# A change to a kernel

A Trainium2 kernel in Tile. Each change is traced through the code before it is run; then its result is given, and at the end why.

## The reference

~~~python
import numpy as np
import jax
import jax.numpy as jnp
def _softmax(x, axis=-1):
    return jax.nn.softmax(x, axis=axis)
def _gelu(x):
    return jax.nn.gelu(x, approximate=True)
def _silu(x):
    return jax.nn.silu(x)
def _sigmoid(x):
    return jax.nn.sigmoid(x)
def _layernorm(x, axis=-1, eps=1e-05):
    m = jnp.mean(x, axis=axis, keepdims=True)
    v = jnp.var(x, axis=axis, keepdims=True)
    return (x - m) / jnp.sqrt(v + eps)
def _scatter_add(tgt, idx, src, axis=0):
    return tgt.at[idx].add(src)
def _segment_sum(src, seg, n):
    return jax.ops.segment_sum(src, seg, n)
kernel_name = 'mk_gnn_preln_d1_gnn_r8_ce48a6'
def setup_inputs(seed: int=0):
    np.random.seed(seed)
    _w = jnp.asarray
    def _rec_inputs():
        import jax
        import jax.numpy as jnp
        _gk = jax.random.key(seed)
        x = -0.000202 + 1 * jax.random.normal(jax.random.fold_in(_gk, 1), (12500, 128), jnp.float32)
        src = jax.random.randint(jax.random.fold_in(_gk, 2), (400000,), 0, 12500, jnp.int32)
        dst = jax.random.randint(jax.random.fold_in(_gk, 3), (400000,), 0, 12500, jnp.int32)
        _o = jnp.argsort(dst, stable=True)
        src = src[_o]
        dst = dst[_o]
        edge_attr_32 = 0.000196303 + 1.00016 * jax.random.normal(jax.random.fold_in(_gk, 11), (400000, 32), jnp.float32)
        return (x, src, dst, edge_attr_32)
    x, src, dst, edge_attr_32 = _rec_inputs()
    def _L0_gnn_setup():
        import jax, jax.numpy as jnp
        import numpy as np
        N, E = (6250, 100000)
        ND, ED, OD = (128, 32, 128)
        key = jax.random.key(seed)
        ks = jax.random.split(key, 12)
        inp = {'x': jax.random.normal(ks[0], (N, ND), dtype=jnp.float32), 'ei': jax.random.randint(ks[1], (2, E), 0, N, dtype=jnp.int64), 'ea': jax.random.normal(ks[2], (E, ED), dtype=jnp.float32), 'w1': jax.random.normal(ks[3], (2 * ND + ED, OD), dtype=jnp.float32) / np.sqrt(2 * ND + ED), 'b1': jnp.zeros((OD,), dtype=jnp.float32), 'w2': jax.random.normal(ks[4], (OD, OD), dtype=jnp.float32) / np.sqrt(OD), 'b2': jnp.zeros((OD,), dtype=jnp.float32), 'w_ih': jax.random.normal(ks[5], (OD, 3 * ND), dtype=jnp.float32) / np.sqrt(OD), 'b_ih': jnp.zeros((3 * ND,), dtype=jnp.float32), 'w_hh': jax.random.normal(ks[6], (ND, 3 * ND), dtype=jnp.float32) / np.sqrt(ND), 'b_hh': jnp.zeros((3 * ND,), dtype=jnp.float32)}
        return inp
    _L0_gnn_all = _L0_gnn_setup()
    _L0_gnn_in = {k: v for k, v in _L0_gnn_all.items() if k in ('w1', 'b1', 'w2', 'b2', 'w_ih', 'b_ih', 'w_hh', 'b_hh')}
    del _L0_gnn_all
    return {'x': x, 'src': src, 'dst': dst, 'edge_attr_32': edge_attr_32, 'L0_gnn_w1': _L0_gnn_in['w1'], 'L0_gnn_b1': _L0_gnn_in['b1'], 'L0_gnn_w2': _L0_gnn_in['w2'], 'L0_gnn_b2': _L0_gnn_in['b2'], 'L0_gnn_w_ih': _L0_gnn_in['w_ih'], 'L0_gnn_b_ih': _L0_gnn_in['b_ih'], 'L0_gnn_w_hh': _L0_gnn_in['w_hh'], 'L0_gnn_b_hh': _L0_gnn_in['b_hh']}
def reference(x, src, dst, edge_attr_32, L0_gnn_w1, L0_gnn_b1, L0_gnn_w2, L0_gnn_b2, L0_gnn_w_ih, L0_gnn_b_ih, L0_gnn_w_hh, L0_gnn_b_hh):
    import jax
    import jax.numpy as jnp
    def _L0_gnn_ref(x, ei, ea, w1, b1, w2, b2, w_ih, b_ih, w_hh, b_hh):
        import jax, jax.numpy as jnp
        import numpy as np
        N, E = (6250, 100000)
        ND, ED, OD = (128, 32, 128)
        s, d = (ei[0], ei[1])
        h = jnp.concatenate([x[s], x[d], ea], axis=-1)
        m = jax.nn.relu(h @ w1 + b1) @ w2 + b2
        agg = jax.ops.segment_sum(m, d, num_segments=x.shape[0])
        gi = agg @ w_ih + b_ih
        gh = x @ w_hh + b_hh
        i_r, i_z, i_n = jnp.split(gi, 3, axis=-1)
        h_r, h_z, h_n = jnp.split(gh, 3, axis=-1)
        r = jax.nn.sigmoid(i_r + h_r)
        z = jax.nn.sigmoid(i_z + h_z)
        n = jnp.tanh(i_n + r * h_n)
        return (1.0 - z) * n + z * x
    edge_index = jnp.stack([src, dst])
    h = jnp.maximum(_layernorm(x, axis=-1), 0.0)
    x = x + _L0_gnn_ref(h, edge_index, edge_attr_32, L0_gnn_w1, L0_gnn_b1, L0_gnn_w2, L0_gnn_b2, L0_gnn_w_ih, L0_gnn_b_ih, L0_gnn_w_hh, L0_gnn_b_hh)
    return x
_drawn_inputs = setup_inputs
def setup_inputs(seed=0):
    import zlib
    import numpy as np
    out = dict(_drawn_inputs(seed))
    spreads = {'L0_gnn_b1': (0.0, 0.1),
     'L0_gnn_b2': (0.0, 0.1),
     'L0_gnn_b_ih': (0.0, 0.766),
     'L0_gnn_b_hh': (0.0, 0.8)}
    factors = {}
    for name, (base, spread) in spreads.items():
        noise = np.random.default_rng([zlib.crc32(name.encode()), seed]).standard_normal(out[name].shape)
        drawn = base * np.exp(spread * noise) if base else spread * noise
        out[name] = jnp.asarray(drawn.astype(out[name].dtype))
    for name, factor in factors.items():
        out[name] = (out[name] * factor).astype(out[name].dtype)
    return out
~~~

## The kernel

This version passes the check below.

~~~python
from contextlib import ExitStack
import concourse.bass as bass
import concourse.tile as tile
from concourse import mybir
from concourse._compat import with_exitstack
from concourse.masks import make_identity
F32 = mybir.dt.float32
F16 = mybir.dt.float16
I32 = mybir.dt.int32
U8 = mybir.dt.uint8
BF16 = mybir.dt.bfloat16
ET = mybir.EngineType
AF = mybir.ActivationFunctionType
ALU = mybir.AluOpType
AX = mybir.AxisListType
N, E, D, DE = 12500, 400000, 128, 32
T = E // 128
SUP = 20
GRP = 4
GPS = SUP // GRP
SUP0 = T % SUP
NS = T // SUP + 1
W = 128 - DE
V = 36
LAST = N - W
NT = -(-N // 128)
NFULL = N // 128
BAT = (4,) + (8,) * 11 + (NFULL - 92, 1)
RAW = 20
GBUFS = 19
EARLY = 11
PLACE = 8
LOAD = 32
STEP = {"act": 4, "dve": 4, "sp": 2}
SPREAD = {"act": 30, "dve": 46, "sp": 12}
NR = 12672
H_AT = 16512
SCALE = 16.0
ROW = 512
FREE, HOLD = -1, -2
@with_exitstack
def tile_gnn(ctx: ExitStack, tc: tile.TileContext, x, src, srcT, dstT, eaT, w1, b1, w2T, b2,
             wih, bih, whh, bhh, out):
    nc = tc.nc
    ctx.enter_context(tc.manual_schedule())
    const = ctx.enter_context(tc.tile_pool(name="const", bufs=1))
    hT_all = const.tile([128, N], F32, name="hT_all")
    h_bytes = hT_all.bitcast(U8)
    gp = ctx.enter_context(tc.tile_pool(name="gp", bufs=GBUFS))
    p2 = ctx.enter_context(tc.tile_pool(name="p2", bufs=2))
    p4 = ctx.enter_context(tc.tile_pool(name="p4", bufs=8))
    p3i = ctx.enter_context(tc.tile_pool(name="p3i", bufs=3))
    early = ExitStack()
    ge = early.enter_context(tc.tile_pool(name="ge", bufs=EARLY, side="right"))
    ps2 = ctx.enter_context(tc.tile_pool(name="ps2", bufs=2, space=bass.MemoryType.PSUM))
    ps1 = ctx.enter_context(tc.tile_pool(name="ps1", bufs=1, space=bass.MemoryType.PSUM))
    dram = ctx.enter_context(tc.tile_pool(name="dram", bufs=1, space=bass.MemoryType.DRAM))
    groups = []
    def tiles(k):
        return (0 if k == 0 else SUP0 + (k - 1) * SUP, SUP0 + k * SUP)
    for k in range(NS):
        t, end = tiles(k)
        while t < end:
            n = min(GRP, end - t)
            groups.append((k, t, n))
            t += n
    NG = len(groups)
    first = {}
    last = {}
    for g, (k, t, n) in enumerate(groups):
        first.setdefault(k, g)
        last[k] = g
    JOBS0 = 2 * EARLY + GBUFS
    BEGIN = {"act": JOBS0, "dve": JOBS0, "sp": JOBS0}
    mode, order = {}, {}
    for m, n in SPREAD.items():
        order[m] = []
    for m, n in SPREAD.items():
        lo = BEGIN[m] + 30
        for i in range(n):
            g = lo + int((i + 0.5) * (NG - 4 - lo) / n)
            while g in mode:
                g += 1
            mode[g] = m
            order[m].append(g)
    CH = PLACE * SUP
    src_i = {}
    def indices(c):
        if c * CH < T:
            n = min(CH, T - c * CH)
            src_i[c] = p3i.tile([128, CH], I32, name="src_i")
            nc.sync.dma_start(src_i[c][:, :n], srcT[:, c * CH:c * CH + n])
    indices(0)
    NPL = -(-NS // PLACE)
    dst_i = {}
    def dst_tile(c):
        if c >= NPL:
            return
        t0, t1 = tiles(c * PLACE)[0], tiles(min(NS, (c + 1) * PLACE) - 1)[1]
        dst_i[c] = p3i.tile([128, PLACE * SUP], I32, name="dst_i", bufs=2)
        nc.sync.dma_start(dst_i[c][:, :t1 - t0], dstT[:, t0:t1])
    ident = const.tile([128, 128], F32, name="ident")
    make_identity(nc, ident)
    ident_bf = const.tile([128, 128], BF16, name="ident_bf")
    nc.vector.tensor_copy(ident_bf, ident)
    unscale = const.tile([128, 128], F16, name="unscale")
    nc.vector.tensor_scalar(unscale, ident, 1.0 / SCALE, None, op0=ALU.mult)
    iota = const.tile([128, V], F16, name="iota")
    nc.gpsimd.iota(iota, pattern=[[1, V]], base=0, channel_multiplier=0,
                   allow_small_or_imprecise_dtypes=True)
    A = dram.tile([N, 2 * D], F16, name="A")
    stats = [dram.tile([NT * 128, 1], F32, name=f"stats{i}") for i in range(2)]
    S = dram.tile([NR, D + 1], F32, name="S")
    G = {}
    def early_group(g):
        return g < EARLY or EARLY + GBUFS <= g < 2 * EARLY + GBUFS
    taker, rings = {}, {True: [], False: []}
    for g in range(NG):
        if g not in mode:
            ring = rings[early_group(g)]
            size = EARLY if early_group(g) else GBUFS
            taker[g] = ring[-size] if len(ring) >= size else -1
            ring.append(g)
    def gather(g):
        if g >= NG:
            return
        if g in mode:
            return
        k, t0, n = groups[g]
        pool = ge if early_group(g) else gp
        G[g] = pool.tile([128, GRP, D], F32, name="G")
        table = x if g < RAW else A
        rows = G[g] if g < RAW else G[g].bitcast(F16)
        for j in range(n):
            c, i = divmod(t0 + j, CH)
            nc.gpsimd.indirect_dma_start(
                out=rows[:, j, :], out_offset=None, in_=table,
                in_offset=bass.IndirectOffsetOnAxis(ap=src_i[c][:, i:i + 1], axis=0))
    for g in range(RAW):
        gather(g)
    def sub(k, j):
        shift = max(0, tiles(k)[0] * 128 * N // E - LAST)
        return min(max(j * GRP * 128 * N // E - 8 + shift, 0), W - V)
    offs = const.tile([128, 2, SUP], F32, name="offs")
    OHB = [[const.tile([128, GRP, W], F32, name=f"OH{j}_{i}") for i in range(2)]
           for j in range(GPS)]
    for j in range(GPS):
        for i, k in enumerate((1, NS - 1)):
            nc.vector.memset(offs[:, i, j * GRP:(j + 1) * GRP], float(sub(k, j)))
            nc.vector.memset(OHB[j][i], 0.0)
    w1a = const.tile([128, D], F32, name="w1a")
    nc.scalar.dma_start(w1a, w1[0:128, :])
    eps = const.tile([128, 1], F32, name="eps")
    nc.vector.memset(eps, 1e-5)
    ones = const.tile([1, 128], F32, name="ones")
    nc.vector.memset(ones, 1.0)
    brow = const.tile([33, 512], F32, name="brow")
    nc.vector.memset(brow, 0.0)
    TOT = [const.tile([128, 2 * W], F32, name=f"TOT{i}") for i in range(2)]
    DEG = [const.tile([33, 2 * W], F32, name=f"DEG{i}") for i in range(2)]
    for i in range(2):
        nc.vector.memset(TOT[i], 0.0)
        nc.vector.memset(DEG[i], 0.0)
        nc.vector.memset(DEG[i][32:33, :W], 1.0)
    def bn(pool, xs, P, n):
        b = pool.tile([128, SUP, 6], F32, name="bn")
        mv = pool.tile([128, SUP, 2], F32, name="mv")
        for j in range(n):
            nc.vector.bn_stats(b[:P, j, :], xs(j))
        for j in range(n):
            nc.vector.bn_aggr(mv[:P, j, :], b[:P, j, :])
        return mv
    def bn_sqrt(pool, mv, P, n):
        s = pool.tile([128, SUP], F32, name="s")
        nc.scalar.activation(s[:P, :n], mv[:P, :n, 1], AF.Sqrt, bias=eps[:P, :])
        return mv, s
    def bn_fin(pool, st, mvs, P, n):
        mv, s = mvs
        y = pool.tile([128, SUP], F32, name="y")
        nc.vector.reciprocal(y[:P, :n], s[:P, :n])
        v = pool.tile([128, SUP], F32, name="v")
        nc.vector.tensor_scalar(v[:P, :n], mv[:P, :n, 1], 1e-5, -0.5, op0=ALU.add, op1=ALU.mult)
        nc.vector.tensor_tensor(v[:P, :n], v[:P, :n], y[:P, :n], op=ALU.mult)
        nc.vector.tensor_tensor(v[:P, :n], v[:P, :n], y[:P, :n], op=ALU.mult)
        nc.vector.scalar_tensor_tensor(st[:P, :n, 0], v[:P, :n], 1.5, y[:P, :n],
                                       op0=ALU.add, op1=ALU.mult)
        nc.vector.scalar_tensor_tensor(st[:P, :n, 1], mv[:P, :n, 0], -1.0, st[:P, :n, 0],
                                       op0=ALU.mult, op1=ALU.mult)
    def relu_norm(o, xi, st):
        nc.scalar.activation(o, xi, AF.Relu, bias=st[:, 1:2], scale=st[:, 0:1])
    st_all = const.tile([128, NT, 2], F32, name="st_all")
    nc.vector.memset(st_all[:, NFULL, :], 0.0)
    with tc.tile_pool(name="pp", bufs=3) as pp:
        bats = [(sum(BAT[:b]), n) for b, n in enumerate(BAT)]
        xs = {}
        def PB(b):
            return 128 if bats[b][0] < NFULL else N - NFULL * 128
        def nodes(t, i0, n, P):
            return t[i0 * 128:i0 * 128 + n * P, :].rearrange("(i p) f -> p i f", p=P)
        def load(b):
            if b < len(bats):
                i0, n = bats[b]
                P = PB(b)
                xs[b] = pp.tile([128, 8, D], F32, name="xs", bufs=5)
                nc.sync.dma_start(xs[b][:P, :n, :], nodes(x, i0, n, P))
        mvs, asb = {}, {}
        def stat(b):
            if b < len(bats):
                i0, n = bats[b]
                mvs[b] = bn(pp, lambda j: xs[b][:PB(b), j, :], PB(b), n)
        def sqr(b):
            if b < len(bats):
                mvs[b] = bn_sqrt(pp, mvs[b], PB(b), bats[b][1])
        def fin(b):
            if b < len(bats):
                i0, n = bats[b]
                bn_fin(pp, st_all[:, i0:i0 + n, :], mvs.pop(b), PB(b), n)
        for b in range(5):
            load(b)
        w1b = const.tile([128, D], F32, name="w1b")
        nc.sync.dma_start(w1b, w1[128:256, :])
        wih_s = const.tile([128, 3 * D], F32, name="wih_s")
        nc.sync.dma_start(wih_s, wih)
        whh_s = const.tile([128, 3 * D], F32, name="whh_s")
        nc.sync.dma_start(whh_s, whh)
        w2T_s = const.tile([128, D], F32, name="w2T_s")
        nc.sync.dma_start(w2T_s, w2T)
        b2_s = const.tile([128, 1], F32, name="b2_s")
        nc.sync.dma_start(b2_s, b2.rearrange("(f o) -> f o", o=1))
        rows = const.tile([1, 6 * D + D], F32, name="rows")
        nc.sync.dma_start(rows[:, 0:384], bih.rearrange("(o f) -> o f", o=1))
        nc.sync.dma_start(rows[:, 384:768], bhh.rearrange("(o f) -> o f", o=1))
        nc.sync.dma_start(rows[:, 768:896], b1.rearrange("(o f) -> o f", o=1))
        RW = []
        for i in range(3):
            r = const.tile([128, D], F32, name=f"RW{i}")
            nc.sync.dma_start(r[W:128, :], w1[256:288, :])
            RW.append(r)
        indices(1)
        base_d = const.tile([1, NS - 1], I32, name="base_d")
        nc.sync.dma_start(base_d, dstT[0:1, SUP0::SUP])
        dst_tile(0)
        stat(0)
        sqr(0)
        fin(0)
        stat(1)
        sqr(1)
        chunks = [(b, c) for b, (i0, n) in enumerate(bats) for c in range(0, n, 4)]
        def chunk(q):
            b, c = chunks[q]
            i0, n = bats[b]
            return b, i0, c, min(n, c + 4), PB(b), (i0 + c) * 128
        pts, pas = {}, {}
        NC = len(chunks)
        for q in range(NC + 3):
            if q < NC:
                b, i0, c, e, P, n0 = chunk(q)
                if c == 0:
                    stat(b + 2)
                    fin(b + 1)
            if 1 <= q <= NC:
                b, i0, c, e, P, n0 = chunk(q - 1)
                pts[q - 1] = ps2.tile([128, 512], F32, name="oh")
                for j in range(c, e):
                    nc.tensor.transpose(pts[q - 1][:, (j - c) * P:(j - c + 1) * P],
                                        xs[b][:P, j, :], ident[:P, :P])
                if e == bats[b][1]:
                    load(b + 5)
            if q >= 3:
                b, i0, c, e, P, n0 = chunk(q - 3)
                if c == 0:
                    asb[b] = pp.tile([128, 8, 2 * D], F16, name="asb", bufs=2)
                hi, lo = asb[b][:P, c:e, :D], asb[b][:P, c:e, D:]
                pa = pas.pop(q - 3)[:P, :e - c, :]
                nc.scalar.activation(hi, pa, AF.Copy, scale=SCALE)
            if q < NC:
                b, i0, c, e, P, n0 = chunk(q)
                for j in range(c, e):
                    relu_norm(xs[b][:P, j, :], xs[b][:P, j, :], st_all[:P, i0 + j, :])
                if e == bats[b][1]:
                    sqr(b + 2)
            if 1 <= q <= NC:
                b, i0, c, e, P, n0 = chunk(q - 1)
                copy = nc.scalar.copy if q % 4 == 0 else nc.vector.tensor_copy
                copy(hT_all[:, n0:n0 + (e - c) * P], pts.pop(q - 1)[:, :(e - c) * P])
            if q >= 3:
                b, i0, c, e, P, n0 = chunk(q - 3)
                nc.vector.scalar_tensor_tensor(lo, pa, SCALE, hi, op0=ALU.mult,
                                               op1=ALU.subtract)
                if e == bats[b][1]:
                    nc.sync.dma_start(nodes(A, i0, e, P), asb[b][:P, :e, :])
            if 2 <= q <= NC + 1:
                b, i0, c, e, P, n0 = chunk(q - 2)
                pas[q - 2] = ps2.tile([128, GRP, D], F32, name="pre")
                for j in range(c, e):
                    nc.tensor.matmul(pas[q - 2][:P, j - c, :],
                                     hT_all[:, n0 + (j - c) * P:n0 + (j - c + 1) * P], w1a,
                                     start=True, stop=True)
        pt = ps2.tile([128, 512], F32, name="oh")
        stT = pp.tile([NT, 2, 128], F32, name="stT", bufs=1)
        for i in range(2):
            nc.tensor.transpose(pt[:NT, i * 128:(i + 1) * 128], st_all[:, :, i], ident)
        nc.vector.tensor_copy(stT.rearrange("i c p -> i (c p)"), pt[:NT, :256])
        for i in range(2):
            nc.sync.dma_start(stats[i].rearrange("(i p) o -> i (p o)", p=128), stT[:, i, :])
    p3 = ctx.enter_context(tc.tile_pool(name="p3", bufs=3, reuse_waits="tile"))
    base_f = const.tile([1, NS], F32, name="base_f")
    nc.vector.tensor_copy(base_f[:, 1:], base_d)
    nc.vector.memset(base_f[:, 0:1], 0.0)
    nc.vector.tensor_scalar(base_f, base_f, float(LAST), 0.0, op0=ALU.min, op1=ALU.max)
    base_i = const.tile([1, NS], I32, name="base_i")
    nc.vector.tensor_copy(base_i, base_f)
    base_b = const.tile([128, NS], F32, name="base_b")
    pm = ps1.tile([128, 512], F32, name="misc")
    nc.tensor.matmul(pm[:, :NS], ones, base_f, start=True, stop=True)
    nc.vector.tensor_copy(base_b, pm[:, :NS])
    dloc = const.tile([128, T], F16, name="dloc")
    lim = const.tile([128, 2, NPL], F32, name="lim")
    def place(c):
        if c >= NPL:
            return
        k0, k1 = c * PLACE, min(NS, (c + 1) * PLACE)
        t0, t1 = tiles(k0)[0], tiles(k1 - 1)[1]
        df = p2.tile([128, PLACE * SUP], F32, name="dst_f")
        nc.vector.tensor_copy(df[:, :t1 - t0], dst_i.pop(c)[:, :t1 - t0])
        if k0 == 0:
            nc.vector.tensor_copy(dloc[:, :SUP0], df[:, :SUP0])
        kb = max(k0, 1)
        tb = tiles(kb)[0]
        nc.vector.tensor_tensor(
            dloc[:, tb:t1].rearrange("p (k t) -> p k t", t=SUP),
            df[:, tb - t0:t1 - t0].rearrange("p (k t) -> p k t", t=SUP),
            base_b[:, kb:k1, None].to_broadcast([128, k1 - kb, SUP]), op=ALU.subtract)
        if k0 == 0:
            nc.vector.tensor_tensor(dloc[:, :SUP0], dloc[:, :SUP0], offs[:, 0, :SUP0],
                                    op=ALU.subtract)
        ke = min(k1, NS - 1)
        te = tb + (ke - kb) * SUP
        v = dloc[:, tb:te].rearrange("p (k t) -> p k t", t=SUP)
        nc.vector.tensor_tensor(v, v, offs[:, 0:1, :].to_broadcast([128, ke - kb, SUP]),
                                op=ALU.subtract)
        if ke < k1:
            nc.vector.tensor_tensor(dloc[:, te:t1], dloc[:, te:t1], offs[:, 1, :],
                                    op=ALU.subtract)
        nc.vector.tensor_reduce(lim[:, 0, c:c + 1], dloc[:, t0:t1], AX.X, ALU.max)
        nc.vector.tensor_reduce(lim[:, 1, c:c + 1], dloc[:, t0:t1], AX.X, ALU.min)
    place(0)
    dst_tile(1)
    b1b = const.tile([128, D], F32, name="b1b")
    pm = ps1.tile([128, 512], F32, name="nd")
    nc.tensor.matmul(pm[:, :D], ones, rows[:, 768:896], start=True, stop=True)
    nc.vector.tensor_copy(b1b, pm[:, :D])
    w2ih = const.tile([128, 3 * D], F32, name="w2ih")
    delta_r = const.tile([1, NS - 1], F32, name="delta_r")
    delta_c = const.tile([1, NS - 1], F32, name="delta_c")
    delta_i = const.tile([1, NS - 1], I32, name="delta_i")
    def node_setup():
        nc.vector.tensor_tensor(delta_r, base_f[:, 1:], base_f[:, :-1], op=ALU.subtract)
        nc.vector.tensor_scalar(delta_c, delta_r, float(W), 0.0, op0=ALU.min, op1=ALU.max)
        nc.vector.tensor_copy(delta_i, delta_c)
        pm = ps1.tile([128, 512], F32, name="nd")
        nc.tensor.matmul(pm[:, :384], w2T_s, wih_s, start=True, stop=True)
        nc.vector.tensor_copy(w2ih, pm[:, :384])
        pm = ps1.tile([128, 512], F32, name="misc")
        nc.tensor.matmul(pm[0:1, :384], b2_s, wih_s, start=True, stop=True)
        nc.vector.tensor_copy(brow[0:1, :384], pm[0:1, :384])
        nc.vector.tensor_tensor(rows[:, 0:256], rows[:, 0:256], rows[:, 384:640], op=ALU.add)
        nc.vector.tensor_copy(brow[32:33, 0:384], rows[:, 0:384])
        nc.vector.tensor_copy(brow[32:33, 384:512], rows[:, 640:768])
    flag = const.tile([1, 1], I32, name="flag")
    def check_windows():
        m = const.tile([128, 2], F32, name="lim1")
        nc.vector.tensor_reduce(m[:, 0:1], lim[:, 0, :], AX.X, ALU.max)
        nc.vector.tensor_reduce(m[:, 1:2], lim[:, 1, :], AX.X, ALU.min)
        bad = const.tile([128, 2], F32, name="bad")
        nc.vector.tensor_scalar(bad[:, 0:1], m[:, 0:1], float(V - 1), None, op0=ALU.is_gt)
        nc.vector.tensor_scalar(bad[:, 1:2], m[:, 1:2], 0.0, None, op0=ALU.is_lt)
        one = const.tile([128, 1], F32, name="one")
        nc.vector.tensor_tensor(one, bad[:, 0:1], bad[:, 1:2], op=ALU.max)
        pm = ps1.tile([128, 512], F32, name="misc")
        nc.tensor.transpose(pm[0:1, :128], one, ident)
        f = const.tile([1, 4], F32, name="flags")
        nc.vector.tensor_reduce(f[:, 0:1], pm[0:1, :128], AX.X, ALU.max)
        nc.vector.tensor_tensor(delta_r, delta_r, delta_c, op=ALU.not_equal)
        nc.vector.tensor_reduce(f[:, 1:2], delta_r, AX.X, ALU.max)
        nc.vector.tensor_scalar(f[:, 2:3], base_f[:, NS - 1:NS], float(LAST), None,
                                op0=ALU.not_equal)
        nc.vector.tensor_reduce(f[:, 3:4], f[:, 0:3], AX.X, ALU.max)
        nc.vector.tensor_copy(flag, f[:, 3:4])
    Ls, xw, hT, regs, dcol, OH, RT, HE, SEG = ({} for _ in range(9))
    def fetch(k):
        if k >= NS:
            return
        t0, t1 = tiles(k)
        Ls[k] = p3.tile([128, SUP * 128], F32, name="L", bufs=2)
        nc.sync.dma_start(Ls[k][W:128, :(t1 - t0) * 128], eaT[:, t0 * 128:t1 * 128])
    def fetch_window(k):
        if k >= NS:
            return
        b = nc.sync.value_load(base_i[0:1, k:k + 1], min_val=0, max_val=LAST)
        regs[k] = b
        xw[k] = p4.tile([W, D], F32, name="xw")
        nc.sync.dma_start(xw[k], x[bass.ds(b, W), :])
        dcol[k] = p4.tile([W, GPS], F32, name="dcol")
    def window(k):
        if k >= NS:
            return
        b = nc.scalar.value_load(base_i[0:1, k:k + 1], min_val=0, max_val=LAST)
        hT[k] = p4.tile([128, W], F32, name="hT")
        nc.scalar.copy(hT[k], hT_all[:, bass.ds(b, W)])
        yield
        pm = ps1.tile([128, 512], F32, name="misc")
        nc.tensor.matmul(pm[:W, :D], hT[k], w1b, start=True, stop=True)
        yield
        nc.vector.tensor_tensor(RW[k % 3][:W, :], pm[:W, :D], b1b[:W, :], op=ALU.add)
    def onehot(g):
        if g >= NG:
            return
        k, t0, n = groups[g]
        j = g - first[k]
        o = sub(k, j)
        if o != sub(1, j):
            nc.vector.memset(OHB[j][k % 2], 0.0)
        OH[g] = OHB[j][k % 2]
        nc.vector.tensor_tensor(
            OH[g][:, :n, o:o + V], dloc[:, t0:t0 + n, None].to_broadcast([128, n, V]),
            iota[:, None, :].to_broadcast([128, n, V]), op=ALU.is_equal)
    def raw_h(g):
        if g < RAW:
            for j in range(groups[g][2]):
                relu_norm(G[g][:, j, :], G[g][:, j, :], HE[g][:, j, :])
    def raw_stats(g):
        if g < RAW:
            n = groups[g][2]
            HE[g] = bn_sqrt(p2, bn(p2, lambda j: G[g][:, j, :], 128, n), 128, n)
    def raw_fin(g):
        if g < RAW:
            n = groups[g][2]
            st = p2.tile([128, GRP, 2], F32, name="st_raw", bufs=4)
            bn_fin(p2, st[:, :n, :], HE[g], 128, n)
            HE[g] = st
    PT, PP = {}, {}
    def flip(g):
        if g >= NG:
            return
        k, t0, n = groups[g]
        PT[g] = ps2.tile([128, 512], F32, name="oh")
        for j in range(n):
            nc.tensor.transpose(PT[g].bitcast(BF16)[:W, j * 128:(j + 1) * 128],
                                OH[g].bitcast(BF16)[:, j, 1::2], ident_bf)
    def unflip(g):
        if g >= NG:
            return
        k, t0, n = groups[g]
        c0 = (t0 - tiles(k)[0]) * 128
        nc.scalar.activation(Ls[k][:W, c0:c0 + n * 128], PT.pop(g).bitcast(BF16)[:W, :n * 128], AF.Copy,
                             accum_out=dcol[k][:, g - first[k]:g - first[k] + 1])
        if g < RAW:
            pt = ps1.tile([128, 512], F32, name="misc")
            for j in range(n):
                nc.tensor.transpose(pt[:, j * 128:(j + 1) * 128], G[g][:, j, :], ident)
            hT = p3.tile([128, 512], F32, name="hTe", bufs=2)
            nc.vector.tensor_copy(hT[:, :n * 128], pt[:, :n * 128])
            HE[g] = hT
    def pre(g):
        if g >= NG:
            return
        k, t0, n = groups[g]
        c0 = (t0 - tiles(k)[0]) * 128
        PP[g] = ps2.tile([128, GRP, D], F32, name="pre")
        rows = g not in HE
        if rows:
            parts = G.pop(g).bitcast(F16)
            for i in range(2):
                nc.tensor.matmul(PP[g][:, :n, :], unscale, parts[:, :n, i * D:(i + 1) * D],
                                 start=i == 0, stop=False)
        for j in range(n):
            nc.tensor.matmul(PP[g][:, j, :], Ls[k][:, c0 + j * 128:c0 + (j + 1) * 128],
                             RW[k % 3], start=not rows, stop=rows and j == n - 1)
            if not rows:
                nc.tensor.matmul(PP[g][:, j, :], HE[g][:, j * 128:(j + 1) * 128], w1a,
                                 start=False, stop=True)
    def relu(g):
        if g >= NG:
            return
        n = groups[g][2]
        RT[g] = p3.tile([128, GRP, D], F32, name="R", bufs=3)
        nc.scalar.activation(RT[g][:, :n, :], PP.pop(g)[:, :n, :], AF.Relu)
        G.pop(g, None)
        HE.pop(g, None)
    def seg(g):
        k, t0, n = groups[g]
        if g == first[k]:
            SEG[k] = ps2.tile([128, 512], F32, name="seg")
        for j in range(n):
            o = 0 if g == first[k] and j == 0 else sub(k, g - first[k])
            e = W if g == first[k] and j == 0 else o + V
            nc.tensor.matmul(SEG[k][:, o:e], RT[g][:, j, :], OH[g][:, j, o:e],
                             start=(g == first[k] and j == 0), stop=(g == last[k] and j == n - 1))
        RT.pop(g)
        OH.pop(g)
    def carry(k, pm):
        cur, prv = TOT[k % 2], TOT[(k + 1) % 2]
        dcur, dprv = DEG[k % 2], DEG[(k + 1) % 2]
        if k == 0:
            nc.vector.tensor_copy(cur[:, :W], SEG[k][:, :W])
            nc.vector.tensor_copy(dcur[0:1, :W], pm[0:1, :W])
        else:
            d = nc.vector.value_load(delta_i[0:1, k - 1:k], min_val=0, max_val=W)
            nc.vector.tensor_tensor(cur[:, :W], SEG[k][:, :W], prv[:, bass.ds(d, W)], op=ALU.add)
            nc.vector.tensor_tensor(dcur[0:1, :W], pm[0:1, :W], dprv[0:1, bass.ds(d, W)],
                                    op=ALU.add)
    def gates_mm(pn, S, dg, hT):
        nc.tensor.matmul(pn[:W, :], dg, brow, start=True, stop=False)
        yield
        nc.tensor.matmul(pn[:W, 0:256], hT, whh_s[:, 0:256], start=False, stop=False)
        nc.tensor.matmul(pn[:W, 384:512], hT, whh_s[:, 256:384], start=False, stop=False)
        yield
        nc.tensor.matmul(pn[:W, 0:384], S, w2ih, start=False, stop=True)
    def gates(pn, xi, hT=None, h=None):
        rz = p2.tile([W, 256], F32, name="rz")
        nc.scalar.activation(rz, pn[:W, 0:256], AF.Sigmoid)
        yield 3
        t = p2.tile([W, D], F32, name="t")
        nc.vector.tensor_tensor(t, rz[:, 0:128], pn[:W, 384:512], op=ALU.mult)
        yield 1
        nc.vector.tensor_tensor(t, t, pn[:W, 256:384], op=ALU.add)
        yield 2
        if h is None:
            h = pn[:W, 256:384]
            nc.tensor.transpose(h, hT, ident)
        nn = p2.tile([W, D], F32, name="nn")
        nc.scalar.activation(nn, t, AF.Tanh)
        yield 2
        d = p2.tile([W, D], F32, name="d")
        nc.vector.tensor_tensor(d, h, nn, op=ALU.subtract)
        yield FREE
        o = p2.tile([W, D], F32, name="o")
        nc.vector.tensor_tensor(o, xi, nn, op=ALU.add)
        yield 1
        nc.vector.tensor_tensor(d, d, rz[:, 128:256], op=ALU.mult)
        yield 1
        nc.vector.tensor_tensor(o, o, d, op=ALU.add)
        yield o
    def node(k):
        ng = last[k] - first[k] + 1
        ds1 = p2.tile([W, 1], F32, name="ds1")
        nc.vector.tensor_reduce(ds1, dcol[k][:, :ng], AX.X, ALU.add)
        yield 1
        pn = ps1.tile([128, 512], F32, name="nd")
        nc.tensor.matmul(pn[0:1, :W], ds1, ident[:W, :W], start=True, stop=True)
        yield 2
        carry(k, pn)
        yield 2
        yield HOLD
        pn = ps1.tile([128, 512], F32, name="nd")
        for _ in gates_mm(pn, TOT[k % 2][:, :W], DEG[k % 2][:, :W], hT[k]):
            yield 1
        yield 2
        for o in gates(pn, xw[k], hT=hT[k]):
            yield o if isinstance(o, int) else 0
        yield 8
        nc.sync.dma_start(out[bass.ds(regs[k], W), :], o)
    pj = []
    late = ExitStack()
    by_hand = [g for m in ("sp", "act", "dve") for g in order[m]]
    NJ = len(by_hand)
    NSP = len(order["sp"])
    place_of = const.tile([NJ, 2], F32, name="place_of")
    for i, (to_sp, to_others) in enumerate(((ROW, 4), (0, H_AT))):
        nc.vector.memset(place_of[:, i:i + 1], float(to_others))
        nc.vector.memset(place_of[:NSP, i:i + 1], float(to_sp))
    A_bytes = A.bitcast(U8).rearrange("n f -> (n f)")
    at = const.tile([NJ, GRP * 128], I32, name="at")
    def job_indices(r):
        t0 = groups[by_hand[r]][1]
        nc.sync.dma_start(at[r:r + 1, :], src[t0 * 128:(t0 + GRP) * 128].rearrange(
            "(o e) -> o e", o=1))
    def one_by_one(m, g):
        k, t0, n = groups[g]
        et = {"act": ET.Activation, "dve": ET.DVE, "sp": ET.SP}[m]
        r = by_hand.index(g)
        if m == "sp":
            G[g] = pj[0].tile([128, GRP, D], F32, name="G_sp")
            rows = G[g].bitcast(U8)
        else:
            HE[g] = pj[0].tile([128, GRP * 128], F32, name=f"HE_{m}")
            he = HE[g].bitcast(U8)
        for e0 in range(0, n * 128, LOAD):
            low, high = (0, ROW * (N - 1)) if m == "sp" else (H_AT, H_AT + 4 * (N - 1))
            _, vals = nc.values_load_multi_w_load_instructions(
                at[r:r + 1, e0:e0 + LOAD], engines=[et], min_val=low, max_val=high,
                skip_runtime_bounds_check_because="src holds numbers of nodes")
            for i, v in enumerate(vals):
                e = e0 + i
                if m == "act":
                    nc.scalar.copy(he[:, e * 4:e * 4 + 4], h_bytes[:, bass.ds(v - H_AT, 4)])
                elif m == "dve":
                    nc.vector.tensor_reduce(he[:, e * 4:e * 4 + 4],
                                            h_bytes[:, bass.ds(v - H_AT, 4), None],
                                            AX.X, ALU.max)
                else:
                    nc.sync.dma_start(rows[e % 128:e % 128 + 1, e // 128, :],
                                      A_bytes[bass.ds(v, ROW)].rearrange("(o f) -> o f", o=1))
                if i % STEP[m] == STEP[m] - 1:
                    yield
    jobs = {}
    for m, gl in order.items():
        start = BEGIN[m]
        for g in gl:
            end = g - (8 if m == "sp" else 4)
            jobs.setdefault(start, []).append((m, g, end - start))
            start = end
    live = {}
    PH = 4
    def run_jobs(g, phase):
        if g == JOBS0 and phase == 0:
            early.close()
            pj.append(late.enter_context(tc.tile_pool(name="pj", bufs=2, side="right")))
        if phase == 0:
            for m, q, span in jobs.get(g, ()):
                steps = groups[q][2] * 128 // STEP[m]
                live[m] = [one_by_one(m, q), g, span, steps, 0]
        for m, job in list(live.items()):
            it, start, span, steps, done = job
            want = -(-steps * ((g - start) * PH + phase + 1) // (span * PH))
            while job[4] < want:
                job[4] += 1
                if next(it, "end") == "end":
                    del live[m]
                    break
    asked = [RAW]
    def gathers(g):
        while asked[0] < NG and (asked[0] in mode or taker[asked[0]] < g + 2):
            gather(asked[0])
            asked[0] += 1
    def run(it):
        for _ in it:
            pass
    gathers(0)
    fetch_window(0)
    fetch(0)
    fetch_window(1)
    fetch(1)
    fetch_window(2)
    run(window(0))
    run(window(1))
    for g in range(6):
        if g < 5:
            onehot(g)
        raw_stats(g)
        if g >= 1:
            raw_fin(g - 1)
            raw_h(g - 1)
        if 4 <= g:
            pre(g - 4)
        if 1 <= g < 5:
            flip(g - 1)
        if 2 <= g < 5:
            unflip(g - 2)
    relu(0)
    nodes_left = []
    windows_left = []
    def step_nodes(g):
        late_by = len(nodes_left) - 2
        ahead = 0
        for q in list(nodes_left):
            it, wait, free = q
            if wait == HOLD:
                wait = HOLD if g < RAW - 6 or ahead else 0
            elif wait > 1 and late_by <= 0:
                wait -= 1
            else:
                wait = next(it, None)
                if wait is None:
                    nodes_left.remove(q)
                elif wait == FREE:
                    q[2], wait = True, 0
            q[1] = wait
            if not q[2]:
                ahead += 1
                if wait != HOLD or ahead == 2:
                    break
    for g in range(NG):
        k, t0, n = groups[g]
        j = g - first[k]
        gathers(g)
        if j == 0:
            if k == 1:
                fetch(2)
            fetch_window(k + 3)
            if k:
                windows_left.append(window(k + 1))
                nodes_left.append([node(k - 1), 0, False])
        if j == 3:
            fetch(k + 2)
        if j == 0 and k % PLACE == 1:
            indices(k // PLACE + 2)
        if j == 0 and k % PLACE == 3:
            place(k // PLACE + 1)
            dst_tile(k // PLACE + 2)
        if g == NG - 40:
            check_windows()
        for r in range(3 * g, min(3 * g + 3, NJ)):
            job_indices(r)
        if g == JOBS0 - 2:
            nc.vector.tensor_scalar(at, at, place_of[:, 0:1], place_of[:, 1:2],
                                    op0=ALU.mult, op1=ALU.add)
        def step(left):
            if next(left[0], "end") == "end":
                left.pop(0)
        def other(phase):
            run_jobs(g, phase)
            if windows_left and phase % 2 == 0:
                step(windows_left)
            for _ in range(max(1, 2 * len(nodes_left) - 3)):
                step_nodes(g)
        other(0)
        raw_fin(g + 5)
        raw_stats(g + 6)
        onehot(g + 5)
        flip(g + 4)
        raw_h(g + 5)
        other(1)
        unflip(g + 3)
        pre(g + 2)
        other(2)
        relu(g + 1)
        seg(g)
        if g == 0:
            node_setup()
        other(3)
    nodes_left.append([node(NS - 1), 0, False])
    for it, _, _ in nodes_left:
        run(it)
    late.close()
    fb = ctx.enter_context(tc.tile_pool(name="fb", bufs=1, side="right"))
    def general_setup():
        z = fb.tile([128, 11 * (D + 1)], F32, name="z")
        nc.vector.memset(z, 0.0)
        Sv = S.rearrange("(p r) f -> p (r f)", p=128)
        for i in range(9):
            nc.sync.dma_start(Sv[:, i * 11 * (D + 1):(i + 1) * 11 * (D + 1)], z)
        low = fb.tile([128, 128], F32, name="low")
        nc.gpsimd.iota(low, pattern=[[-1, 128]], base=0, channel_multiplier=1,
                       allow_small_or_imprecise_dtypes=True)
        nc.vector.tensor_scalar(low, low, 0.0, None, op0=ALU.is_gt)
        spare = fb.tile([128, 1], F32, name="spare")
        nc.gpsimd.iota(spare, pattern=[[1, 1]], base=N, channel_multiplier=1,
                       allow_small_or_imprecise_dtypes=True)
        return low, spare
    def rows_of(o, table, idx):
        nc.gpsimd.indirect_dma_start(
            out=o, out_offset=None, in_=table,
            in_offset=bass.IndirectOffsetOnAxis(ap=idx[:, 0:1], axis=0))
    def general_edges(i, low, spare):
        isrc = fb.tile([128, 1], I32, name="isrc")
        nc.sync.dma_start(isrc, srcT[:, bass.ds(i, 1)])
        idst = fb.tile([128, 1], I32, name="idst")
        nc.sync.dma_start(idst, dstT[:, bass.ds(i, 1)])
        ea = fb.tile([128, 128], F32, name="ea")
        nc.sync.dma_start(ea[W:128, :], eaT[:, bass.ds(i * 128, 128)])
        parts = fb.tile([128, 2 * D], F16, name="parts")
        rows_of(parts, A, isrc)
        xd = fb.tile([128, D], F32, name="xd")
        rows_of(xd, x, idst)
        sd = [fb.tile([128, 1], F32, name=f"sd{i}") for i in range(2)]
        for i in range(2):
            rows_of(sd[i], stats[i], idst)
        nc.scalar.activation(xd, xd, AF.Relu, bias=sd[1], scale=sd[0])
        pm = ps1.tile([128, 512], F32, name="misc")
        nc.tensor.transpose(pm[:, :D], xd, ident)
        hT = fb.tile([128, D], F32, name="hT")
        nc.vector.tensor_copy(hT, pm[:, :D])
        pn = ps1.tile([128, 512], F32, name="nd")
        nc.tensor.matmul(pn[:, :D], hT, w1b, start=True, stop=False)
        nc.tensor.matmul(pn[:, :D], ea[W:128, :], RW[0][W:128, :], start=False, stop=True)
        R = fb.tile([128, D + 1], F32, name="R1")
        ag = fb.tile([128, D], F32, name="ag")
        nc.vector.tensor_tensor(ag, parts[:, :D], parts[:, D:], op=ALU.add)
        nc.vector.scalar_tensor_tensor(ag, ag, 1.0 / SCALE, b1b, op0=ALU.mult, op1=ALU.add)
        nc.vector.tensor_tensor(ag, ag, pn[:, :D], op=ALU.add)
        nc.scalar.activation(R[:, :D], ag, AF.Relu)
        nc.vector.memset(R[:, D:D + 1], 1.0)
        df = fb.tile([128, 1], F32, name="df")
        nc.vector.tensor_copy(df, idst)
        dw = fb.tile([128, 128], F32, name="dw")
        nc.vector.tensor_copy(dw, df.to_broadcast([128, 128]))
        pm = ps1.tile([128, 512], F32, name="misc")
        nc.tensor.transpose(pm[:, :128], dw, ident)
        M = fb.tile([128, 128], F32, name="M")
        nc.vector.tensor_tensor(M, pm[:, :128], dw, op=ALU.is_equal)
        pn = ps1.tile([128, 512], F32, name="nd")
        nc.tensor.matmul(pn[:, :D + 1], M, R, start=True, stop=True)
        nc.vector.tensor_tensor(M, M, low, op=ALU.mult)
        cnt = fb.tile([128, 1], F32, name="cnt")
        nc.vector.tensor_reduce(cnt, M, AX.X, ALU.max)
        mv = fb.tile([128, 1], F32, name="mv1")
        nc.vector.tensor_tensor(mv, spare, df, op=ALU.subtract)
        nc.vector.tensor_tensor(mv, mv, cnt, op=ALU.mult)
        nc.vector.tensor_tensor(mv, mv, df, op=ALU.add)
        ito = fb.tile([128, 1], I32, name="ito")
        nc.vector.tensor_copy(ito, mv)
        sg = fb.tile([128, D + 1], F32, name="sg")
        rows_of(sg, S, idst)
        nc.vector.tensor_tensor(sg, sg, pn[:, :D + 1], op=ALU.add)
        nc.gpsimd.indirect_dma_start(
            out=S, out_offset=bass.IndirectOffsetOnAxis(ap=ito[:, 0:1], axis=0),
            in_=sg, in_offset=None)
    def general_nodes(sl):
        xn = fb.tile([W, D], F32, name="xn")
        nc.sync.dma_start(xn, x[sl, :])
        sn = fb.tile([W, 2], F32, name="sn")
        for i in range(2):
            nc.sync.dma_start(sn[:, i:i + 1], stats[i][sl, :])
        Sn = fb.tile([W, D + 1], F32, name="Sn")
        nc.sync.dma_start(Sn, S[sl, :])
        h = fb.tile([W, D], F32, name="hn")
        relu_norm(h, xn, sn)
        pm = ps1.tile([128, 512], F32, name="misc")
        nc.tensor.transpose(pm[:, 0:W], h, ident[:W, :W])
        nc.tensor.transpose(pm[:, 128:128 + W], Sn[:, :D], ident[:W, :W])
        nc.tensor.transpose(pm[0:1, 256:256 + W], Sn[:, D:D + 1], ident[:W, :W])
        hT = fb.tile([128, W], F32, name="hnT")
        nc.vector.tensor_copy(hT, pm[:, 0:W])
        ST = fb.tile([128, W], F32, name="SnT")
        nc.vector.tensor_copy(ST, pm[:, 128:128 + W])
        nc.vector.tensor_copy(DEG[0][0:1, :W], pm[0:1, 256:256 + W])
        pn = ps1.tile([128, 512], F32, name="nd")
        for _ in gates_mm(pn, ST, DEG[0][:, :W], hT):
            pass
        for o in gates(pn, xn, h=h):
            pass
        nc.sync.dma_start(out[sl, :], o)
    f = nc.values_load(flag[0:1, 0:1], min_val=0, max_val=1)
    with tc.If(f == 1):
        consts = general_setup()
        with tc.For_i(0, T, 1) as i:
            general_edges(i, *consts)
        with tc.For_i(0, N // W, 1) as i:
            general_nodes(bass.ds(i * W, W))
        general_nodes(slice(LAST, N))
_OUTS = [((12500, 128), 'float32')]
def kernel(**inputs):
    import numpy as _np
    import concourse.bacc as _bacc
    import concourse.tile as _tile
    from concourse import mybir as _mybir
    from concourse.bass_utils import run_bass_kernel_spmd as _run
    a = {k: _np.asarray(v) for k, v in inputs.items()}
    ins = {
        "x": a["x"],
        "src": a["src"],
        "srcT": a["src"].reshape(T, 128).T,
        "dstT": a["dst"].reshape(T, 128).T,
        "eaT": a["edge_attr_32"].T,
        "w1": a["L0_gnn_w1"],
        "b1": a["L0_gnn_b1"],
        "w2T": a["L0_gnn_w2"].T,
        "b2": a["L0_gnn_b2"],
        "wih": a["L0_gnn_w_ih"],
        "bih": a["L0_gnn_b_ih"],
        "whh": a["L0_gnn_w_hh"],
        "bhh": a["L0_gnn_b_hh"],
    }
    nc = _bacc.Bacc("TRN2", target_bir_lowering=False, num_devices=1)
    arrays, args = {}, []
    for name, v in ins.items():
        v = _np.ascontiguousarray(v)
        arrays[f"in_{name}"] = v
        args.append(nc.dram_tensor(f"in_{name}", v.shape, _mybir.dt.from_np(v.dtype),
                                   kind="ExternalInput").ap())
    for i, (shape, dtype) in enumerate(_OUTS):
        dt = _mybir.dt.from_np(_np.dtype(dtype))
        args.append(nc.dram_tensor(f"out_{i}", shape, dt, kind="ExternalOutput").ap())
    with _tile.TileContext(nc) as tc:
        tile_gnn(tc, *args)
    r = _run(nc, [arrays], core_ids=[0])
    return r.results[0]["out_0"]
~~~

## The check

Each version is built for the chip and then run in the instruction-level simulator with its race detector on. The run must end, and the outputs must be finite and agree with the reference within bounds. A version can fail by a data race, a semaphore race, a deadlock, NaN or inf, wrong values, a read of memory that it has not written, or a refusal by the build. The simulator fills memory that was never written with NaN and refuses most reads of bytes that still belong to an earlier tile. Tile gives a tile its slot at its first write; tiles of one tag take their slots in the order in which the code first writes them, while other ready work may be reordered; a deadlock over slots is found when the kernel is built.

## Change 1, to the kernel above

~~~diff
--- before.py
+++ after.py
@@ -478,7 +478,7 @@
             nc.tensor.matmul(PP[g][:, j, :], Ls[k][:, c0 + j * 128:c0 + (j + 1) * 128],
                              RW[k % 3], start=not rows, stop=rows and j == n - 1)
             if not rows:
-                nc.tensor.matmul(PP[g][:, j, :], HE[g][:, j * 128:(j + 1) * 128], w1a,
+                nc.tensor.matmul(PP[g][:, j, :], HE[g][:, j * 128:(j + 1) * 128].bitcast(F32), w1a,
                                  start=False, stop=True)
     def relu(g):
         if g >= NG:
@@ -570,6 +570,9 @@
     for i, (to_sp, to_others) in enumerate(((ROW, 4), (0, H_AT))):
         nc.vector.memset(place_of[:, i:i + 1], float(to_others))
         nc.vector.memset(place_of[:NSP, i:i + 1], float(to_sp))
+    first_of_two = const.tile([128, 2], I32, name="first_of_two")
+    nc.vector.memset(first_of_two[:, 0:1], -1)
+    nc.vector.memset(first_of_two[:, 1:2], 0)
     A_bytes = A.bitcast(U8).rearrange("n f -> (n f)")
     at = const.tile([NJ, GRP * 128], I32, name="at")
     def job_indices(r):
@@ -584,7 +587,7 @@
             G[g] = pj[0].tile([128, GRP, D], F32, name="G_sp")
             rows = G[g].bitcast(U8)
         else:
-            HE[g] = pj[0].tile([128, GRP * 128], F32, name=f"HE_{m}")
+            HE[g] = pj[0].tile([128, GRP * 128], I32 if m == "dve" else F32, name=f"HE_{m}")
             he = HE[g].bitcast(U8)
         for e0 in range(0, n * 128, LOAD):
             low, high = (0, ROW * (N - 1)) if m == "sp" else (H_AT, H_AT + 4 * (N - 1))
@@ -596,14 +599,19 @@
                 if m == "act":
                     nc.scalar.copy(he[:, e * 4:e * 4 + 4], h_bytes[:, bass.ds(v - H_AT, 4)])
                 elif m == "dve":
-                    nc.vector.tensor_reduce(he[:, e * 4:e * 4 + 4],
-                                            h_bytes[:, bass.ds(v - H_AT, 4), None],
-                                            AX.X, ALU.max)
+                    if i % 2:
+                        a, b = (h_bytes[:, bass.ds(u - H_AT, 4)].bitcast(I32)
+                                for u in (vals[i - 1], v))
+                        nc.vector.tensor_scalar(HE[g].bitcast(I32)[:, e - 1:e + 1], first_of_two,
+                                                a, b, op0=ALU.bitwise_and, op1=ALU.bitwise_xor)
                 else:
                     nc.sync.dma_start(rows[e % 128:e % 128 + 1, e // 128, :],
                                       A_bytes[bass.ds(v, ROW)].rearrange("(o f) -> o f", o=1))
                 if i % STEP[m] == STEP[m] - 1:
                     yield
+        if m == "dve":
+            two = HE[g].bitcast(I32).rearrange("p (e two) -> p e two", two=2)
+            nc.vector.tensor_tensor(two[:, :, 0], two[:, :, 0], two[:, :, 1], op=ALU.bitwise_xor)
     jobs = {}
     for m, gl in order.items():
         start = BEGIN[m]
~~~

### Trace

1. The hunks in order.
 - `pre`: the stationary operand `HE[g][:, j * 128:(j + 1) * 128]` gains `.bitcast(F32)`.
 - `const` gains `first_of_two`, [128, 2] I32, 8 bytes a partition, with two memsets (-1 and 0).
 - `one_by_one`: the tile `HE_dve` in pool `pj` becomes I32, same size and tag.
 - `one_by_one`, dve arm: one `tensor_reduce` per element becomes one `tensor_scalar` per two elements, with two [128, 1] pointer scalars out of `h_bytes`, writing columns e-1 and e.
 - `one_by_one`, after both loops: a new `tensor_tensor` xor over the even columns of the whole tile, for dve only.

2. The arithmetic of the pair. The input is `first_of_two` = (-1, 0), and the ops are `bitwise_and` with a and then `bitwise_xor` with b. Column e-1 gets (-1 & a) ^ b = a ^ b. Column e gets (0 & a) ^ b = b. So after the loops the odd columns hold right values, and the even columns hold a xor of two nodes' bit patterns. The even columns become right only through the tail, `two[:, :, 0] ^ two[:, :, 1]`, which gives (a ^ b) ^ b = a. The algebra is sound provided the tail runs on every tile.

3. Are the operands legal? The Trainium skill, on DVE scalar operands and raw-bit mode, says that a 4-byte pointer scalar reaches the lane as raw bits in bit-vector mode, and that two pointer scalars must share a dtype. Here both are I32. All three SBUF operands start at partition 0 and hold 128 partitions, so no quadrant difference arises. The slice `h_bytes[:, bass.ds(u - H_AT, 4)].bitcast(I32)` has a register offset. The register holds H_AT + 4·node, a multiple of 4, and four bytes make one I32. How the builder rescales a register offset under a bitcast is not printed, so that part stays open.

4. Who writes `first_of_two`? Two memsets cover columns 0 and 1, issued before the main loop, and the first job starts at g = 41. They cover both elements on all partitions. The generator expression unpacks to two values. `vals[i - 1]` exists because only odd i take the branch. Thus i = 1 writes columns e0 and e0+1, and i = 31 writes e0+30 and e0+31. Every column of the 512 is written once before the tail.

5. Does `pre` read the right type? `HE[g]` for dve is I32 viewed as F32. For act and for raw groups (`hTe`) it is F32 viewed as F32. Sizes agree, so the matmul operand is the intended 128 columns. This hunk closes.

6. When does the tail run? `one_by_one` is a generator, and the tail stands after its last `yield`. The yields occur at `i % STEP[m] == STEP[m] - 1` with STEP 4: 32/4 = 8 per load, 512/32 = 16 loads, so 128 yields. A call `next(it)` numbered 128 stops at the 128th yield. The tail needs a 129th call. Does `run_jobs` make it?

7. The schedule by hand. T = 3125, SUP0 = 5, NS = 157, so NG = 2 + 156·5 = 782. JOBS0 = 2·11 + 19 = 41, and lo = 71. For dve, n = 46 and (782 - 4 - 71)/46 = 15.37. The first dve group is 71 + int(7.68) = 78; act's first is 82, so 78 is free. The job starts at 41 and ends at 78 - 4 = 74, span 33. The next is 71 + int(23.05) = 94, with end 90; the loop sets `start = end`, so it starts at exactly 74.

8. The first job through `run_jobs`. `steps = groups[q][2] * 128 // STEP[m]` = 128. `want` is the ceiling of 128·((g - 41)·4 + phase + 1)/132.
 - At g = 41, phase 0: ceil(128/132) = 1, one call.
 - At g = 57, phase 3: 128·68/132 = 65.9, so 66 calls in total.
 - At g = 73, phase 3: (32·4 + 4) = 132, so want = 128 exactly.
 By then the loop `while job[4] < want` has made the 128th call, and it stops there. The generator is suspended at its last yield.

9. At g = 74, phase 0, `for m, q, span in jobs.get(g, ())` comes first, and `live[m] = [one_by_one(m, q), g, span, steps, 0]` overwrites the entry for "dve". The old generator has lost its only reference; it is closed at its yield, and the tail is never traced. Only after this does the loop over `live.items()` call `next`, on the new generator. In the old code nothing useful stood after the last yield, so this replacement cost nothing.

10. A middle job and the last. Job two has start 74, end 90, span 16: at g = 89, phase 3, want = 128·64/64 = 128, and at g = 90 it is replaced. All the dve jobs are chained by `start = end`, so 45 of 46 lose the tail. The last has no successor: at g = end, phase 0, want exceeds 128, the 129th call runs the tail, and that tile is right, still ahead of `pre(g + 2)`, which reaches the group at g = end + 2.

11. What do the lost tails do? `pre(78)` is called at g = 76 and reads `HE[78]` with even columns equal to a ^ b as F32. The values come from `hT_all`, the relu of a layer norm, so the sign bits are 0. A value in [2, 4) has exponent field 0x80, and one in [1, 2) has 0x7F; their xor is 0xFF, which is Inf or, with any differing mantissa, NaN. For roughly normal data, one partition meets this with chance about 2·0.021·0.136 = 0.006, so over 128 partitions about half of the edge pairs hold one. Xors such as 0x80 ^ 0x7E = 0xFE are finite but near 1e38, and overflow in sums.

12. Spread of it. The matmul with `w1a` sums over partitions, so a single NaN fills the edge's row of `PP`. `relu` copies it to `RT`, and `seg` multiplies it by the one-hot, where NaN times 0 is still NaN, over the columns o to o+V. `carry` adds it to `TOT`, and the gates send it to `out`. Whatever Relu does with NaN, non-finite values already stand in PSUM. Should that element be suppressed, the huge values would still give wrong results.

13. Remaining places. Does the xor pair race with `pre`? Tile tracks the accesses on `HE[g]`, and all writes to it precede `pre` in program order. `pj` has two bufs per tag; tag, shape and bytes are unchanged. Space grows by one small const tile. Engine order between the DVE writes and the one surviving tail is Tile's to guard, through the same tile.

14. Weighing. The lost tail is certain from the printed generator and `run_jobs`, independent of schedule, and its first visible effect is NaN in even columns from group 78 on. The only earlier possible stop is a build refusal of the bitcast on a register-offset slice, which no printed line supports. The forecast is NaN or Inf, with finite wrong values as the lesser alternative.

Verdict before the run: it produces NaN or inf (chance of passing: 4 in 100).

### Result

The version produced NaN or inf.

~~~text
NonfiniteError: HE_dve_4153 has 47 nan elements, 0.286865234375%
~~~

## Trying a fix

Steps 6 to 9 hold: the xor after the last `yield` never runs. In `HE_dve_4153`, 47 NaN at 0.286865234375% means 16384 elements, one 128 by 128 operand; step 11's 0.006 over its 8192 even-column elements predicts about 49. The xor must precede that `yield`.

~~~diff
--- before.py
+++ after.py
@@ -608,9 +608,10 @@
                     nc.sync.dma_start(rows[e % 128:e % 128 + 1, e // 128, :],
                                       A_bytes[bass.ds(v, ROW)].rearrange("(o f) -> o f", o=1))
+                if m == "dve" and e == n * 128 - 1:
+                    two = HE[g].bitcast(I32).rearrange("p (e two) -> p e two", two=2)
+                    nc.vector.tensor_tensor(two[:, :, 0], two[:, :, 0], two[:, :, 1],
+                                            op=ALU.bitwise_xor)
                 if i % STEP[m] == STEP[m] - 1:
                     yield
-        if m == "dve":
-            two = HE[g].bitcast(I32).rearrange("p (e two) -> p e two", two=2)
-            nc.vector.tensor_tensor(two[:, :, 0], two[:, :, 0], two[:, :, 1], op=ALU.bitwise_xor)
     jobs = {}
     for m, gl in order.items():
~~~

The call numbered 128 now writes columns 510 and 511, runs the xor and then yields, so every dve tile is finished before its job is replaced and before `pre` reads it. Step counts, slots and space stay as they were. The xor reads and writes the same even elements, ordered through the tile. What remains is a wrong register offset under the bitcast, hidden so far by the NaN; the predicted NaN count speaks for sound operands. Chance of passing: 88 in 100.

The patched version passed the check.

The run confirms that emitting the xor before the last `yield` cures the fault; the hunks were tested only together, and the patched version was not run on a chip. It gives up no part of the change and adds no order beyond the tile's own. "Never runs" is too strong: by step 10 the last dve job ran it. By the code, `run_jobs` could instead exhaust the old generator before `live[m] = [...]` replaces it; that was not run.

## Why change 1 failed

The rule comes from the code: work after a generator's last `yield` needs one more call than there are yields, and a driver that counts only the yields may not make it. In the original kernel no instruction followed the last `yield`, so dropping the generator cost nothing. A run on a chip would also read the unfinished tiles (not run), because the program itself lacks the instructions.

The trace in hindsight. The forecast was right, and steps 6 to 9, which decided it, hold. Recounted, NG = 782, first dve group 78, second 94 and spans 33 and 16 hold too. Step 3 left open the bitcast of a register-offset slice, an unprinted matter of the builder; the patched version's pass settles that it builds and gives values within bounds in the simulator. Step 12's path through `PP`, `seg` and `TOT` was not seen, since the message stops at `HE_dve`.

To carry over. When a change puts instructions after the last `yield` of a generator that emits code, count the calls its driver makes against the yields, and look for a replacement such as `live[m] = [...]` that discards it while suspended.
